# A change to a kernel

A Trainium2 kernel in Tile for eight cores. Each change is traced through the code before it is run; then its result is given, and at the end why.

## The inputs

From the reference program:

~~~python
kernel_name = 'mk_decoder_postln_d1_seqx_r8_305cf8'
~~~

The reference program's inputs, by name, type and shape, before any split over the cores:

~~~text
x: bfloat16 [2, 512, 128]
ctx_1024: bfloat16 [2, 154, 128]
L0_attn_Wq: bfloat16 [128, 128]
L0_attn_Wk: bfloat16 [128, 128]
L0_attn_Wv: bfloat16 [128, 128]
L0_attn_Wo: bfloat16 [128, 128]
L0_attn_bo: bfloat16 [128]
L0_xattn_Wq: bfloat16 [128, 128]
L0_xattn_bq: bfloat16 [128]
L0_xattn_Wk: bfloat16 [128, 128]
L0_xattn_bk: bfloat16 [128]
L0_xattn_Wv: bfloat16 [128, 128]
L0_xattn_bv: bfloat16 [128]
L0_xattn_Wo: bfloat16 [128, 128]
L0_xattn_bo: bfloat16 [128]
L0_ffn_gate_w: bfloat16 [15, 128]
L0_ffn_fc1_w: bfloat16 [15, 256, 128]
L0_ffn_fc1_b: bfloat16 [15, 256]
L0_ffn_geglu_mult: bfloat16 [15, 128]
L0_ffn_fc2_w: bfloat16 [15, 128, 128]
L0_ffn_fc2_b: bfloat16 [15, 128]
L0_ffn_s_fc1_w: bfloat16 [512, 128]
L0_ffn_s_fc1_b: bfloat16 [512]
L0_ffn_s_geglu_mult: bfloat16 [256]
L0_ffn_s_fc2_w: bfloat16 [128, 256]
L0_ffn_s_fc2_b: bfloat16 [128]
~~~

## The kernel

This version passes the check below. Parts that the changes do not touch are left out, as marked.

~~~python
import math
import numpy as np
import ml_dtypes
from concourse import mybir, bass
from concourse.libnrt import PhysicalAddress, get_dma_mask_from_physical, logical_to_physical_core_id
AF = mybir.ActivationFunctionType
OP = mybir.AluOpType
F32 = mybir.dt.float32
BF = mybir.dt.bfloat16
AX = mybir.AxisListType
ET = mybir.EngineType
KT = [26, 58, 90, 122, 154]
GA, GB = (4, 3), (2, 1, 0)
KGW = (154, 90)
KGA, KGB = 308, 270
SW = KGA + KGB + 5 * 256
NEG = -1.0e10
NA, NB = 88, 40
ARR = dict(wk=11.0, x=11.35, wv=11.6, wq=11.95, wk2=12.4, cst=12.8, bk=12.95, ctx=13.0, bv=13.45, wo=13.5, bo=14.0, w1_0=15.0, bq=15.3, wv2=15.2, pc=15.75,
           wo2=15.65, stair=16.0, wq2=15.95, bo2=16.25, w2_0=16.6, gw=16.9, mul=17.4, w1_1=18.3, b1=18.6, w1_2=19.7, b2=20.0, w1_3=20.4, w2_1=22.2, ws2=22.7)
def input_shard_spec():
    return {"x": ("core_a", None, None), "ctx_1024": ("core_a", None, None)}
def _consts():
    bf = ml_dtypes.bfloat16
    p = np.arange(128)
    cen = np.eye(128) - 1.0 / 128
    bd = (p[:, None] // 8 == p[None, :] // 8).astype(np.float64)
    r8 = np.zeros((128, 128))
    r8[:8] = (np.arange(8)[:, None] == p[None, :] % 8)
    cst = np.concatenate([cen, bd, r8], axis=1).astype(bf)
    rs = (p[:, None] % 8 == np.arange(8)[None, :]).astype(np.float64)
    pc = np.zeros((8, 128, 168))
    stair = np.zeros((8, 8, SW))
    for pid in range(8):
        j = pid % 4
        for t in range(5):
            m = rs.copy()
            full = np.full((8, 256), NEG)
            for r in range(8):
                i = 352 + 32 * t + 4 * r + j
                if i < 358:
                    m[:, r] = 0.0
                    full[r, :KT[t]] = 0.0
                else:
                    full[r, :i - 357] = 0.0
            k = 0 if t in GA else 1
            o = KGA * k + KGW[k] * (GA, GB)[k].index(t)
            stair[pid, :, o:o + KGW[k]] = full[:, :KGW[k]]
            o = KGA + KGB + 256 * t
            stair[pid, :, o:o + 256] = full
            i = (GA + GB).index(t)
            pc[pid, :, 8 * i:8 * i + 8] = m
        for q in range(128):
            pc[pid, :, 40 + q] = 1.0 if 4 * q + j < 358 else 0.0
    return cst, pc.astype(bf), stair.astype(bf)
class Op:
    __slots__ = ("e", "alts", "fn", "dur", "preds", "succs", "prio", "ready", "start", "end", "lat", "i", "ps", "done", "bias")
class Plan:
    LAT = {"P": 0.19, "A": 0.15, "D": 0.13, "G": 0.13, "Q": 0.0, "*": 0.15}
    def __init__(self, nbanks):
        self.ops = []
        self.wr = {}
        self.rd = {}
        self.nbanks = nbanks
    def add(self, e, fn, dur, r=(), w=(), at=0.0, bias=0.0):
        o = Op()
        o.alts = [(e, fn, dur / 1000.0)] if isinstance(e, str) else [(e_, f_, d_ / 1000.0) for e_, f_, d_ in e]
        e = o.alts[0][0] if len(o.alts) == 1 else "*"
        o.e, o.fn, o.dur, o.lat, o.i = e, o.alts[0][1], min(a[2] for a in o.alts), self.LAT[e], len(self.ops)
        o.preds, o.succs, o.ready, o.done, o.bias = {}, [], at, False, bias
        o.ps = [t for t in w if isinstance(t, Lazy) and t.psum]
        def dep(q, lat):
            if q is not o:
                o.preds[q] = max(o.preds.get(q, 0.0), lat)
        for t in r:
            for q in self.wr.get(t, ()):
                dep(q, 0.0 if q.e == "P" == e else q.lat)
        for t in w:
            for q in self.wr.get(t, ()):
                dep(q, 0.0 if q.e == e != "*" else q.lat)
            for q in self.rd.get(t, ()):
                dep(q, 0.0 if q.e == e != "*" else q.lat)
        for t in r:
            self.rd.setdefault(t, []).append(o)
        for t in w:
            self.wr.setdefault(t, []).append(o)
        for t in list(r) + list(w):
            if isinstance(t, Lazy) and t.psum:
                t.users.append(o)
        self.ops.append(o)
        return o
    def after(self, o, q, lat=0.0):
        o.preds[q] = max(o.preds.get(q, 0.0), lat)
    def run(self):
# ... lines 95 to 97 left out
        for o in reversed(self.ops):
            o.prio = o.dur + max([l + s.prio for s, l in o.succs], default=0.0) + o.bias
        n = {o: len(o.preds) for o in self.ops}
        free = {e: 8.75 for e in "PADGQ"}
        cand = [o for o in self.ops if n[o] == 0]
        banks = [None] * self.nbanks
        order = []
        def bank_for(o):
            need = [t for t in o.ps if t.bank is None]
            if not need:
                return 0.0, []
            t = need[0]
            opts = []
# ... lines 111 to 157 left out
class Lazy:
    def __init__(self, make, psum=False, spare=0):
        self.make, self.psum, self.spare = make, psum, spare
        self.t, self.bank, self.users = None, None, []
    def __getitem__(self, k):
        if self.t is None:
            self.t = self.make(self)
        return self.t[k]
def kernel(tc, ins, outs):
    nc = tc.nc
    P, A, D, G, S = nc.tensor, nc.scalar, nc.vector, nc.gpsimd, nc.sync
    g = lambda n: ins["L0_" + n]
    cst_np, pc_np, stair_np = _consts()
    cst_d = nc.inline_tensor(cst_np, name="cst_d")
    pc_d = nc.inline_tensor(pc_np, name="pc_d")
    st_d = nc.inline_tensor(stair_np, name="st_d")
    out = outs[0]
    mm, tr = P.matmul, P.transpose
    pl = Plan(7)
    with tc.sbuf_pool(name="sb", bufs=1) as sb, tc.psum_pool(name="ps", bufs=1) as pp:
        def T(shape, name, dt=BF):
            return sb.tile(shape, dt, name=name)
        def PS(shape, name, dt=F32, spare=0):
            return Lazy(lambda s: pp.tile(shape, dt, name=name, tag=f"bank{s.bank}", bufs=1), True, spare)
        def pe(fn, cols, r, w, **k):
            return pl.add("P", fn, cols * 0.55, r, w, **k)
        def act(fn, n, r, w, psum=True, ptr=0, **k):
            return pl.add("A", fn, n / 1.2 + (51 if psum else 93) + 93 * ptr, r, w, **k)
        def dve(fn, n, r, w, mode=1, ptr=0, **k):
            return pl.add("D", fn, 67 + n / (0.96 * mode) + 60 * ptr, r, w, **k)
        def cpy(dst, src, n, r, w, mode=1, **k):
            return pl.add([("A", lambda: A.copy(dst(), src()), n / 1.2 + 51), ("D", lambda: D.tensor_copy(dst(), src()), 67 + n / (0.96 * mode))], None, 0, r, w, **k)
        def pool(fn, dur, r, w, **k):
            return pl.add("G", fn, dur, r, w, **k)
        col = lambda ap: ap.rearrange("(p o) -> p o", o=1)
        row = lambda ap: ap.rearrange("(o f) -> o f", o=1)
        bc = lambda ap, sh: ap.to_broadcast(sh)
        with tc.manual_schedule(engines={ET.PE, ET.Activation, ET.DVE, ET.Pool, ET.SP}):
# ... lines 196 to 216 left out
            def f():
                D.memset(v2[:, 1, :], 0.0)
                D.memset(v2[0:26, 1, 128:129], 1.0)
                D.memset(v2[:, 0, 128:129], 1.0)
                D.memset(k2[:, 154:256], 0.0)
            pl.add("D", f, 160, w=["v2", "k2"], at=10.2)
            def f():
                D.tensor_scalar(out=nid[:], in0=ident, scalar1=-1.0, scalar2=None, op0=OP.mult)
                D.tensor_copy(id32[:], ident[0:NB, 0:NB])
                D.memset(combA[:, 15:16], 1.0)
                D.memset(combB[:, 15:16], 1.0)
            pl.add("D", f, 230, w=["nid", "macomb", "mbcomb"], at=10.4)
            xT = T([128, 512], "xT")
            wv = T([128, 128], "wv"); wq = T([128, 128], "wq"); wo = T([128, 128], "wo")
            wk2 = T([128, 128], "wk2"); wv2 = T([128, 128], "wv2"); wq2 = T([128, 128], "wq2"); wo2 = T([128, 128], "wo2")
            bo = T([128, 1], "bo"); bo2 = T([128, 1], "bo2"); bq = T([128, 1], "bq"); bk = T([128, 1], "bk"); bv = T([128, 1], "bv")
            cst = T([128, 384], "cst"); pc = T([128, 168], "pc"); ctx = T([77, 2, 128], "ctx")
            w1T = T([128, 15, 256], "w1T"); ws1T = T([128, 512], "ws1T"); w2T = T([128, 15, 128], "w2T"); ws2T = T([128, 2, 128], "ws2T")
            f1 = g("ffn_fc1_w"); f2 = g("ffn_fc2_w")
            gw = T([15, 128], "gw"); mul17 = T([17, 128], "mul17"); b2 = T([16, 128], "b2")
            fl = lambda ap: ap.rearrange("p e f -> p (e f)")
            rw = lambda ap: ap.rearrange("e f d -> (e f) d")
            pid_g = G.partition_id()
            S.dma_start_transpose(out=xT[:], in_=ins["x"][0])
            A.dma_start(out=wv[:], in_=g("attn_Wv")[:, :])
            A.dma_start(out=wq[:], in_=g("attn_Wq")[:, :])
            A.preload_act_table_set("natural_log_exp_and_others")
            S.dma_start(out=cst[:], in_=cst_d[:, :])
            S.dma_start(out=ctx[:], in_=ins["ctx_1024"][0].rearrange("(p s) d -> p s d", s=2))
            A.dma_start(out=wk2[:], in_=g("xattn_Wk")[:, :])
            A.dma_start(out=wo[:], in_=g("attn_Wo")[:, :])
            A.dma_start(out=wv2[:], in_=g("xattn_Wv")[:, :])
            for t, n in ((bk, "xattn_bk"), (bv, "xattn_bv"), (bo, "attn_bo"), (bq, "xattn_bq")):
                G.dma_start(out=t[:], in_=col(g(n)))
            G.dma_start(out=pc[:], in_=pc_d[bass.ds(pid_g, 1), :, :].rearrange("a p f -> (a p) f"))
            G.dma_start(out=stair[0:8, :], in_=st_d[bass.ds(pid_g, 1), :, :].rearrange("a p f -> (a p) f"))
            S.dma_start_transpose(out=fl(w1T[:, 0:5]), in_=rw(f1[0:5]))
            S.dma_start(out=wo2[:], in_=g("xattn_Wo")[:, :])
            S.dma_start(out=wq2[:], in_=g("xattn_Wq")[:, :])
            S.dma_start_transpose(out=fl(w2T[:, 0:5]), in_=rw(f2[0:5]))
            S.dma_start_transpose(out=fl(w1T[:, 5:10]), in_=rw(f1[5:10]))
            S.dma_start_transpose(out=fl(w1T[:, 10:15]), in_=rw(f1[10:15]))
            S.dma_start_transpose(out=ws1T[:], in_=g("ffn_s_fc1_w")[:, :])
            S.dma_start_transpose(out=fl(w2T[:, 5:15]), in_=rw(f2[5:15]))
            S.dma_start_transpose(out=ws2T[:], in_=g("ffn_s_fc2_w")[:, :])
            G.dma_start(out=bo2[:], in_=col(g("xattn_bo")))
            G.dma_start(out=gw[:], in_=g("ffn_gate_w")[:, :])
            G.dma_start(out=mul17[0:15, :], in_=g("ffn_geglu_mult")[:, :])
            G.dma_start(out=mul17[15:17, :], in_=g("ffn_s_geglu_mult").rearrange("(u f) -> u f", u=2))
            G.dma_start(out=b1[0:15, :], in_=g("ffn_fc1_b")[:, :])
            G.dma_start(out=b1[15:17, :].rearrange("u (a f) -> u a f", a=2), in_=g("ffn_s_fc1_b").rearrange("(a u f) -> u a f", a=2, u=2))
            G.dma_start(out=b2[0:15, :], in_=g("ffn_fc2_b")[:, :])
            G.dma_start(out=b2[15:16, :], in_=row(g("ffn_s_fc2_b")))
            cen = cst[:, 0:128]; bd = cst[:, 128:256]; r8 = cst[:, 256:384]
            for key, t in ARR.items():
                pl.add("Q", None, 0, w=[key], at=t)
            pl.add("Q", None, 0, w=["A0"], at=12.1)
            pl.add("G", None, 0, w=["G0"], at=17.5)
            wT = T([128, 3, 128], "wT")
            for i, (nm, w) in enumerate((("wk", wk), ("wv", wv), ("wq", wq))):
                wp = PS([128, 128], f"wp{i}", BF)
                pe(lambda w=w, wp=wp: tr(wp[:], w[:], ident), 180, [nm], [wp])
                cpy(lambda i=i: wT[:, i, :], lambda wp=wp: wp[:], 128, [wp] + (["A0"] if i else []), [f"wT{i}"], mode=2)
            xo = xT[:].rearrange("d (p n) -> d n p", n=4)[:, bass.ds(pid_t % 4, 1), :].rearrange("d o p -> d (o p)")
            kp = [PS([128, 256], f"kp{i}") for i in range(2)]
            qp = PS([128, 128], "qp")
            ek = [T([128, 256], f"ek{i}", F32) for i in range(2)]
# ... lines 284 to 286 left out
                def f(i=i):
                    for n in (2 * i, 2 * i + 1):
                        mm(kp[i][:, 128 * (n % 2):128 * (n % 2) + 128], xT[:, 128 * n:128 * n + 128], wT[:, 0, :], start=False, stop=(n % 2 == 1))
# ... lines 290 to 295 left out
                def f(i=i, vp=vp):
                    for n in range(2):
                        mm(vp[:, n, :], xT[:, 128 * (2 * i + n):128 * (2 * i + n) + 128], wT[:, 1, :], start=(n == 0), stop=(n == 1))
# ... lines 299 to 306 left out
            def f():
                for n in range(4):
                    mm(kva[:], phik[n // 2][:, n % 2, :], vaug[:, n, :], start=(n == 0), stop=(n == 3))
            pe(f, 500, ["phik0", "phik1", "vaug0", "vaug1"], [kva])
            ksb = T([128, 128], "ksb"); kvb = T([128, 128], "kvb")
            dve(lambda: D.tensor_tensor(out=ksb[:], in0=bc(kva[:, 128:129], [128, 128]), in1=bd, op=OP.mult), 128, [kva, "cst"], ["ksb"])
            dve(lambda: D.tensor_tensor(out=kvb[:], in0=kva[:, 0:128], in1=bd, op=OP.mult), 128, [kva, "cst"], ["kvb"])
# ... lines 314 to 329 left out
                def f(z=z, n=n, lo=lo, hi=hi):
                    mm(z[:], cen, bc(bo[:], [128, n]), start=True, stop=False)
                    mm(z[:], cen, xo[:, lo:hi], start=False, stop=False)
# ... lines 333 to 347 left out
            def f():
                mm(kkp[:], ident, bc(bk[:], [128, 154]), start=True, stop=False)
                mm(kkp[:], wk2[:], ctxT[:], start=False, stop=True)
# ... lines 351 to 353 left out
            def f():
                mm(vp2[:, 0, :], bc(bv[:], [128, 128]), ident, start=True, stop=False)
                mm(vp2[0:26, 1, :], bc(bv[:], [128, 26]), ident, start=False, stop=False)
                mm(vp2[0:26, 1, :], ctxT[:, 128:154], wv2[:], start=False, stop=False)
                mm(vp2[:, 0, :], ctxT[:, 0:128], wv2[:], start=False, stop=True)
            pe(f, 900, ["ctxT", "wv2", "bv"], [vp2])
            cpy(lambda: v2[:, 0, 0:128], lambda: vp2[:, 0, :], 128, [vp2], ["v2"])
            cpy(lambda: v2[0:26, 1, 0:128], lambda: vp2[0:26, 1, :], 128, [vp2], ["v2"])
            vmp = PS([128, 1], "vmp")
            def f():
                mm(vmp[:], v2[:, 0, 0:128], ones[:, 0:1], start=True, stop=False)
                mm(vmp[:], v2[:, 1, 0:128], ones[:, 0:1], start=False, stop=True)
            pe(f, 80, ["v2"], [vmp])
            vm = T([128, 1], "vm", F32); VM = T([128, 128], "VM")
            dve(lambda: D.tensor_scalar(out=vm[:], in0=vmp[:], scalar1=1.0 / 154, scalar2=None, op0=OP.mult), 1, [vmp], ["vm"])
            dve(lambda: D.tensor_scalar(out=VM[:], in0=pc[:, 40:168], scalar1=vm[:], scalar2=None, op0=OP.mult), 34, ["vm", "pc"], ["VM"])
            wom = T([128, 1], "wom", F32); wo2c = T([128, 128], "wo2c")
            def f():
                D.tensor_reduce(out=wom[:], in_=wo2[:], op=OP.add, axis=AX.X)
                D.tensor_scalar(out=wom[:], in0=wom[:], scalar1=-1.0 / 128, scalar2=None, op0=OP.mult)
            dve(f, 280, ["wo2"], ["wom"])
            dve(lambda: D.tensor_scalar(out=wo2c[:], in0=wo2[:], scalar1=wom[:], scalar2=None, op0=OP.add), 34, ["wom", "wo2"], ["wo2c"])
            z2a = PS([128, NA], "z2a")
            def f():
                mm(z2a[:], cen, bc(bo2[:], [128, NA]), start=True, stop=False)
                mm(z2a[:], wo2c[:], VM[:, 0:NA], start=False, stop=False)
                mm(z2a[:], cen, x1["a"][:], start=False, stop=True)
            pe(f, 264, ["x1a", "wo2c", "VM", "bo2", "cst"], [z2a])
            sq2 = T([128, NA], "sq2"); lv2 = T([128, NA], "lv2", F32); rs2 = T([128, NA], "rs2", F32); x2a = T([128, NA], "x2a")
            va2 = PS([128, NA], "va2")
            act(lambda: A.activation(out=sq2[:], in_=z2a[:], func=AF.Square), NA, [z2a], ["sq2"])
            pe(lambda: mm(va2[:], ovr[:], sq2[:], start=True, stop=True), NA, ["sq2"], [va2])
            act(lambda: A.activation(out=lv2[:], in_=va2[:], func=AF.Ln, bias=1e-5), NA, [va2, "set6"], ["lv2"])
            act(lambda: A.activation(out=rs2[:], in_=lv2[:], func=AF.Exp, scale=-0.5), NA, ["lv2", "set6"], ["rs2"], psum=False)
            dve(lambda: D.tensor_tensor(out=x2a[:], in0=z2a[:], in1=rs2[:], op=OP.mult), NA, [z2a, "rs2"], ["x2a"])
            z1s = T([128, NB], "z1s"); q2 = T([128, NB], "q2"); bqd = T([128, 128], "bqd"); bq32 = T([128, 1], "bq32", F32)
            cpy(lambda: z1s[:], lambda: z1["b"][:], NB, [z1["b"]], ["z1s"])
            q2p = PS([128, NB], "q2p")
            pe(lambda: mm(q2p[:], wq2[:], z1s[:], start=True, stop=True), 40, ["z1s", "wq2"], [q2p])
            dve(lambda: D.tensor_tensor(out=q2[:], in0=q2p[:], in1=rs1["b"][:], op=OP.mult), NB, [q2p, "rs1b"], ["q2"])
            def f():
                D.tensor_copy(bq32[:], bq[:])
                D.tensor_scalar(out=bqd[:], in0=bd, scalar1=bq32[:], scalar2=None, op0=OP.mult)
# ... lines 397 to 402 left out
            PT = [T([128, 3, 128], f"PT{i}") for i in range(2)]
# ... lines 404 to 408 left out
            for k, gr in enumerate((GA, GB)):
# ... lines 410 to 412 left out
                dve(lambda k=k, n=n, t0=t0: D.tensor_tensor(out=qeT[k][:], in0=bc(q2[:, 8 * t0:8 * (t0 + n)].rearrange("p (t o r) -> p t o r", t=n, o=1), [128, n, 16, 8]),
                                                            in1=bc(bd.rearrange("p (o h r) -> p o h r", o=1, h=16), [128, n, 16, 8]), op=OP.mult),
                    128 * n, ["q2", "cst"], [f"qex{k}"], mode=2)
                qx = lambda t, k=k, t0=t0: qeT[k][:, t - t0].rearrange("p h r -> p (h r)")
                so = KGA * k
                def f(k=k, so=so, kw=kw, n=n):
                    mm(lgp[k][:].rearrange("p t k -> p (t k)"), r8, stair[:, so:so + n * kw], start=True, stop=False)
                    mm(lgp[k][:], bqd[:], bc(k2[:, 0:kw].rearrange("p (o k) -> p o k", o=1), [128, n, kw]), start=False, stop=False)
                pe(f, 2 * n * kw, ["stair", "cst", "k2", "bqd", "sq1b"], [lgp[k]])
                def f(k=k, gr=gr, qx=qx, kw=kw):
                    for i, t in enumerate(gr):
                        mm(lgp[k][:, i, :], qx(t), k2[:, 0:kw], start=False, stop=(t == gr[-1]))
                pe(f, n * kw, [f"qex{k}", "k2"], [lgp[k]])
                def f(k=k):
                    for i, (t, c) in enumerate(chk[k]):
                        mm(ptp[k][:, i, :], sF(t, c), r8, start=(i == 0), stop=False)
                    for i, (t, c) in enumerate(chk[k]):
                        mm(ptp[k][:, i, :], k2[:, 128 * c:128 * c + 128], bqd[:], start=False, stop=False)
                pe(f, 768, ["stair", "cst", "k2", "bqd", "sq1b"], [ptp[k]])
                def f(k=k, qx=qx):
                    for i, (t, c) in enumerate(chk[k]):
                        mm(ptp[k][:, i, :], k2[:, 128 * c:128 * c + 128], qx(t), start=False, stop=False)
                pe(f, 384, [f"qex{k}", "k2"], [ptp[k]])
                mx = T([128, n], f"mx{k}")
                dve(lambda k=k, mx=mx: D.tensor_reduce(out=mx[:], in_=lgp[k][:], op=OP.max, axis=AX.X), n * kw, [lgp[k]], [f"mx{k}"])
                def f(k=k, gr=gr, mx=mx):
                    for i, (t, c) in enumerate(chk[k]):
                        q = gr.index(t)
                        mm(ptp[k][:, i, :], bc(mx[:, q:q + 1], [128, 128]), nid[:], start=False, stop=(i == 2))
                pe(f, 384, [f"mx{k}", "nid"], [ptp[k]])
                act(lambda k=k: A.activation(out=PT[k][:], in_=ptp[k][:], func=AF.Exp, scale=sc), 384, [ptp[k], "set6"], [f"PT{k}"])
                def f(k=k):
                    if k == 0:
                        mm(avp[0][:, 0, :], PT[0][:, 0, :], v2[:, 0, :], start=True, stop=False)
                        mm(avp[0][:, 0, :], PT[0][:, 1, :], v2[:, 1, :], start=False, stop=False)
                        mm(avp[0][:, 1, :], PT[0][:, 2, :], v2[:, 0, :], start=False, stop=True)
                    else:
                        for i in range(3):
                            mm(avp[1][:, i, :], PT[1][:, i, :], v2[:, 0, :], start=(i == 0), stop=(i == 2))
# ... lines 452 to 460 left out
                def f(k=k, gr=gr):
                    for i, t in enumerate(gr):
                        mm(atp[:, 8 * t:8 * t + 8], Pm[k][:, i, :], rsl[k][:, i, :], start=(k == 0 and i == 0), stop=(k == 1 and i == 2))
                pe(f, 45 * n, [f"Pm{k}", f"rsl{k}"], [atp])
            cpy(lambda: at[:], lambda: atp[:], NB, [atp], ["at"])
            z2b = PS([NB, 128], "z2b"); z2t = PS([128, NB], "z2t")
            def f():
                mm(z2b[:], bc(bo2[:], [128, NB]), cen, start=True, stop=False)
                mm(z2b[:], x1["b"][:], cen, start=False, stop=False)
                mm(z2b[:], VM[:, NA:128], wo2c[:], start=False, stop=False)
            pe(f, 384, ["x1b", "bo2", "cst", "VM", "wo2c", "PT1"], [z2b])
            def f():
                mm(z2t[:], cen, bc(bo2[:], [128, NB]), start=True, stop=False)
                mm(z2t[:], cen, x1["b"][:], start=False, stop=False)
                mm(z2t[:], wo2c[:], VM[:, NA:128], start=False, stop=False)
            pe(f, 160, ["x1b", "bo2", "cst", "VM", "wo2c", "PT1"], [z2t])
            pe(lambda: mm(z2b[:], at[:], wo2c[:], start=False, stop=True), 128, ["at", "wo2c"], [z2b])
            pe(lambda: mm(z2t[:], wo2c[:], at[:], start=False, stop=True), 40, ["at", "wo2c"], [z2t])
            z2s = T([128, NB], "z2s"); st2 = T([NB, 6], "st2", F32); mv2 = T([NB, 2], "mv2", F32); ve2 = T([NB, 1], "ve2", F32)
            rsb = T([NB, 1], "rsb", F32); x2b = T([128, NB], "x2b")
            dve(lambda: D.bn_stats(st2[:], z2b[:]), 128, [z2b], ["st2"])
            dve(lambda: D.bn_aggr(mv2[:], st2[:]), 8, ["st2"], ["mv2"])
            dve(lambda: D.tensor_scalar(out=ve2[:], in0=mv2[:, 1:2], scalar1=1e-5, scalar2=None, op0=OP.add), 1, ["mv2"], ["ve2"])
# ... lines 484 to 487 left out
            dve(lambda: D.tensor_tensor(out=x2b[:], in0=z2s[:], in1=rbp[:], op=OP.mult), NB, ["z2s", rbp], ["x2b"])
# ... lines 489 to 497 left out
            dve(lambda: D.tensor_copy(gT[:], gtp[:, 0:15]), 15, [gtp], ["gT"])
            w2m = [T([128, n, 128], f"w2m{i}") for i, n in enumerate((5, 5, 5, 2))]
            for i in range(4):
                n = (5, 5, 5, 2)[i]
                srcw = w2T[:, 5 * i:5 * i + n] if i < 3 else ws2T[:]
                for lo, hi in ((0, 2), (2, n)) if n > 2 else ((0, 2),):
                    pool(lambda i=i, lo=lo, hi=hi, srcw=srcw: G.tensor_tensor(
                        out=w2m[i][:, lo:hi], in0=srcw[:, lo:hi], in1=bc(mulT[:, 5 * i + lo:5 * i + hi].rearrange("f (u o) -> f u o", o=1), [128, hi - lo, 128]), op=OP.mult),
                        285 * (hi - lo), [("w2_0", "w2_1", "w2_1", "ws2")[i], "mulT", "G0"], [f"w2m{i}"])
            w2 = lambda u: w2m[u // 5][:, u % 5, :]
            w2key = lambda u: f"w2m{u // 5}"
            def f():
                G.memset(everyA[:], 0.0)
                G.memset(everyB[:], 0.0)
            pl.add("G", f, 2000, r=["w2m0", "w2m1", "w2m2", "w2m3"], w=["every"])
            def gate(x2, xk, n, nm, comb, tanh, gT, gk):
                gp = PS([n, 16], nm + "gp")
                pe(lambda: mm(gp[:, 0:15], x2, gT[:], start=True, stop=True), 40, [xk, gk], [gp])
                m8 = T([n, 8], nm + "m8", F32); lc = T([n, 15], nm + "lc", F32); th = T([n, 15], nm + "th", F32)
                dn = T([n, 15], nm + "dn", F32); rr = T([n, 15], nm + "rr", F32); e = T([n, 15], nm + "e", F32)
                S_ = T([n, 1], nm + "S", F32); cu = T([n, 15], nm + "cu", F32); den = T([n, 1], nm + "den", F32); rd = T([n, 1], nm + "rd", F32)
                dve(lambda: D.max(m8[:], gp[:, 0:15]), 15, [gp], [nm + "m8"])
                dve(lambda: D.tensor_scalar(out=lc[:], in0=gp[:, 0:15], scalar1=m8[:, 0:1], scalar2=None, op0=OP.subtract), 15, [gp, nm + "m8"], [nm + "lc"], ptr=1)
                if tanh:
                    act(lambda: A.activation(out=th[:], in_=lc[:], func=AF.Tanh, scale=rsb[:]), 15, [nm + "lc", "gelu", "rsb"], [nm + "th"], psum=False)
                    dve(lambda: D.tensor_scalar(out=dn[:], in0=th[:], scalar1=-1.0, scalar2=1.0, op0=OP.mult, op1=OP.add), 15, [nm + "th"], [nm + "dn"])
                    dve(lambda: D.reciprocal(rr[:], dn[:]), 90, [nm + "dn"], [nm + "rr"])
                    dve(lambda: D.scalar_tensor_tensor(out=e[:], in0=th[:], scalar=1.0, in1=rr[:], op0=OP.add, op1=OP.mult, accum_out=S_[:]), 15, [nm + "th", nm + "rr"], [nm + "e"])
                else:
                    act(lambda: A.activation(out=e[:], in_=lc[:], func=AF.Exp, accum_out=S_[:]), 15, [nm + "lc", "set6"], [nm + "e"], psum=False, ptr=1)
                dve(lambda: D.scalar_tensor_tensor(out=cu[:], in0=gp[:, 0:15], scalar=m8[:, 2:3], in1=e[:], op0=OP.is_ge, op1=OP.mult, accum_out=den[:]), 15, [gp, nm + "m8", nm + "e"], [nm + "cu"], ptr=1)
                dve(lambda: D.scalar_tensor_tensor(out=den[:], in0=S_[:], scalar=1e-20, in1=den[:], op0=OP.mult, op1=OP.add), 1, [nm + "e", nm + "cu"], [nm + "den"])
                dve(lambda: D.reciprocal(rd[:], den[:]), 8, [nm + "den"], [nm + "rd"])
                dve(lambda: D.tensor_scalar(out=comb[:, 0:15], in0=cu[:], scalar1=rd[:], scalar2=None, op0=OP.mult), 15, [nm + "cu", nm + "rd"], [nm + "comb"], ptr=1)
                ctp2 = PS([16, n], nm + "ctp", BF)
                combT = T([16, n], nm + "cT")
                pe(lambda: tr(ctp2[:], comb[:], ident[0:n, 0:n]), 110, [nm + "comb"], [ctp2])
                cpy(lambda: combT[:], lambda: ctp2[:], n, [ctp2], [nm + "cT"], mode=2)
                return combT
            def moe(x2, xk, n, groups, nm, comb, tanh, mine, pre, poolmul):
                combT = gate(z2s[:], "z2s", n, nm, comb, True, gTh, "gT") if tanh else gate(x2, xk, n, nm, comb, False, gT, "gT")
                z3 = PS([n, 128], nm + "z3")
                def f():
                    mm(z3[:], x2, ident, start=True, stop=False)
                    mm(z3[:], combT[:], b2[:], start=False, stop=False)
                pe(f, 400, [xk, nm + "cT", "b2"], [z3])
                last = groups[-1]
                for (u0, un) in groups:
                    hp = [PS([128, un, n], f"{nm}h{a}_{u0}", spare=1) for a in range(2)]
                    keys = [sorted({w1key[(u, a)] for u in range(u0, u0 + un)}) for a in range(2)]
                    ce = max(0, min(un, 15 - u0))
                    for a in (1, 0):
                        def f(a=a, u0=u0, un=un, hp=hp):
                            mm(hp[a][:], b1[:, 128 * a:128 * a + 128], bc(ident[:, u0:u0 + un].rearrange("k (u o) -> k u o", o=1), [128, un, n]), start=True, stop=False)
                            for u in range(un):
                                mm(hp[a][:, u, :], w1(u0 + u, a), x2, start=False, stop=(u == un - 1))
                        pe(f, 2 * un * n, [xk, "b1"] + keys[a] + (["gelu"] if a == 1 else []), [hp[a]])
                    gl = T([128, un, n], f"{nm}gl{u0}"); a_ = T([128, un, n], f"{nm}a{u0}")
                    act(lambda gl=gl, hp=hp: A.activation(out=gl[:], in_=hp[1][:], func=AF.Gelu), un * n, [hp[1], "gelu"], [f"{nm}gl{u0}"])
                    ak = f"{nm}a{u0}"
                    if ce > 0:
                        cb = PS([128, ce, n], f"{nm}cb{u0}", spare=1)
                        def f(ce=ce, u0=u0, cb=cb):
                            for u in range(ce):
                                mm(cb[:, u, :], bc(comb[:, u0 + u:u0 + u + 1], [n, 128]), ident[0:n, 0:n], start=(u == 0), stop=(u == ce - 1))
                        pe(f, ce * max(n, 60), [nm + "comb"], [cb])
                        t1 = T([128, ce, n], f"{nm}t{u0}")
                        if pre:
                            cs = T([128, ce, n], f"{nm}cs{u0}")
                            cpy(lambda cs=cs: cs[:], lambda cb=cb: cb[:], ce * n, [cb], [f"{nm}cs{u0}"])
                            dve(lambda t1=t1, hp=hp, cs=cs, ce=ce: D.tensor_tensor(out=t1[:], in0=hp[0][:, 0:ce], in1=cs[:], op=OP.mult), ce * n, [hp[0], f"{nm}cs{u0}"], [f"{nm}t{u0}"])
                            if poolmul:
                                pool(lambda t1=t1, gl=gl, a_=a_, ce=ce: G.tensor_tensor(out=a_[:, 0:ce], in0=gl[:, 0:ce], in1=t1[:], op=OP.mult), ce * n * 2.2, [f"{nm}gl{u0}", f"{nm}t{u0}"], [ak])
                            else:
                                dve(lambda t1=t1, gl=gl, a_=a_, ce=ce: D.tensor_tensor(out=a_[:, 0:ce], in0=gl[:, 0:ce], in1=t1[:], op=OP.mult), ce * n, [f"{nm}gl{u0}", f"{nm}t{u0}"], [ak], mode=2)
                        else:
                            dve(lambda t1=t1, gl=gl, hp=hp, ce=ce: D.tensor_tensor(out=t1[:], in0=gl[:, 0:ce], in1=hp[0][:, 0:ce], op=OP.mult), ce * n, [hp[0], f"{nm}gl{u0}"], [f"{nm}t{u0}"])
                            dve(lambda t1=t1, cb=cb, a_=a_, ce=ce: D.tensor_tensor(out=a_[:, 0:ce], in0=t1[:], in1=cb[:], op=OP.mult), ce * n, [cb, f"{nm}t{u0}"], [ak])
                    if ce < un:
                        dve(lambda gl=gl, hp=hp, a_=a_, ce=ce, un=un: D.tensor_tensor(out=a_[:, ce:un], in0=gl[:, ce:un], in1=hp[0][:, ce:un], op=OP.mult), (un - ce) * n, [hp[0], f"{nm}gl{u0}"], [ak])
                    def f(a_=a_, u0=u0, un=un):
                        for u in range(un):
                            mm(z3[:], a_[:, u, :], w2(u0 + u), start=False, stop=(u0 + u == 16))
                    pe(f, 128 * un, [ak] + sorted({w2key(u) for u in range(u0, u0 + un)}), [z3])
                st6 = T([n, 6], nm + "st6", F32); mv = T([n, 2], nm + "mv", F32); r3 = T([n, 1], nm + "r3", F32)
                dve(lambda: D.bn_stats(st6[:], z3[:]), 128, [z3], [nm + "st"])
                dve(lambda: D.bn_aggr(mv[:], st6[:]), 8, [nm + "st"], [nm + "mv"])
                if tanh:
                    l3 = T([n, 1], nm + "l3", F32)
                    act(lambda: A.activation(out=l3[:], in_=mv[:, 1:2], func=AF.Ln, bias=1e-5), 1, [nm + "mv", "set6b"], [nm + "l3"], psum=False)
                    act(lambda: A.activation(out=r3[:], in_=l3[:], func=AF.Exp, scale=-0.5), 1, [nm + "l3", "set6b"], [nm + "r3"], psum=False)
                else:
                    def f():
                        G.tensor_scalar(out=r3[:], in0=mv[:, 1:2], scalar1=1e-5, scalar2=None, op0=OP.add)
                        G.tensor_tensor(out=r3[:], in0=r3[:], in1=mhalf[0:n, :], op=OP.pow)
                    pool(f, 780, [nm + "mv"], [nm + "r3"])
                return dve(lambda: D.tensor_scalar(out=mine[:], in0=z3[:], scalar1=mv[:, 0:1], scalar2=r3[:], op0=OP.subtract, op1=OP.mult), 128, [z3, nm + "mv", nm + "r3"], [nm + "mine"], ptr=2)
            mineA = T([NA, 128], "mineA"); mineB = T([NB, 128], "mineB")
            gelu_ld = pl.add("A", lambda: A.preload_act_table_set("gelu_and_others"), 1283, [], ["gelu"])
            moe(x2a[:], "x2a", NA, [(0, 5), (5, 5), (10, 5), (15, 2)], "ma", combA, False, mineA, True, False)
            n6 = len(pl.ops)
            moe(x2b[:], "x2b", NB, [(0, 8), (8, 9)], "mb", combB, True, mineB, False, False)
            for o in pl.rd.get("set6", []):
                pl.after(gelu_ld, o)
            back = pl.add("A", lambda: A.preload_act_table_set("natural_log_exp_and_others"), 1283, [], [])
            for o in pl.rd.get("gelu", []):
                if o.e == "A":
                    pl.after(back, o)
            for o in pl.rd.get("set6b", []):
                pl.after(o, back)
            order = topo(pl.ops)
            pl.ops = order
            sched = pl.run()
            warm = pp.tile([128, 256], F32, name="warm", tag="warm", bufs=1)
            tprev = 10.4
            for o in sched:
                if o.fn is None:
                    continue
                if o.e == "P":
                    gap = (o.start - tprev) * 1000
                    rate = 0.83 if o.start < 14.0 else 0.53
                    c = int(gap * 0.8 / rate) // 64 * 64 if o.start < 36.0 else 0
                    while c >= 64:
                        k = min(c, 256)
# ... lines 622 to 642 left out
        S.dma_start(out=ov[0:NA], in_=everyA[:].rearrange("p (b n) d -> p b n d", b=2))
        S.dma_start(out=ov[NA:128], in_=everyB[:].rearrange("p (b n) d -> p b n d", b=2))
# ... lines 645 to 650 left out
    out, st = [], [o for o in ops if n[o] == 0]
# ... lines 652 to 661 left out
~~~

## The check

Each version is built for the chip and then run in the instruction-level simulator with its race detector on. The run must end, and the outputs must be finite and agree with the reference within bounds. A version can fail by a data race, a semaphore race, a deadlock, NaN or inf, wrong values, a read of memory that it has not written, or a refusal by the build. The simulator fills memory that was never written with NaN and refuses most reads of bytes that still belong to an earlier tile. Tile gives a tile its slot at its first write; tiles of one tag take their slots in the order in which the code first writes them, while other ready work may be reordered; a deadlock over slots is found when the kernel is built. The race detector takes semaphore waits and drains, with what follows from them, as order. Queue order serves between TensorE's matmuls and transposes, except in the row-tile case below; on another engine it does not order a compute instruction's write after an earlier compute instruction's read, whatever the distance. It also counts as data races, when nothing orders them, two engines on one PSUM bank and 32-partition quadrant, reads included; two matmuls from different row tiles of one tiling mode into one bank and quadrant; and two Pool instructions in which different Q7 cores both read or both write the same 16 partitions, the cores being counted from each operand's start partition. A wait on an engine's compute instruction covers its earlier compute instructions. Most reads of SBUF or PSUM bytes last written under another tensor's name are refused, padding included.

## Change 1, to the kernel above

~~~diff
--- before.py
+++ after.py
@@ -16,8 +16,8 @@
 SW = KGA + KGB + 5 * 256
 NEG = -1.0e10
 NA, NB = 88, 40
-ARR = dict(wk=11.0, x=11.35, wv=11.6, wq=11.95, wk2=12.4, cst=12.8, bk=12.95, ctx=13.0, bv=13.45, wo=13.5, bo=14.0, w1_0=15.0, bq=15.3, wv2=15.2, pc=15.75,
-           wo2=15.65, stair=16.0, wq2=15.95, bo2=16.25, w2_0=16.6, gw=16.9, mul=17.4, w1_1=18.3, b1=18.6, w1_2=19.7, b2=20.0, w1_3=20.4, w2_1=22.2, ws2=22.7)
+ARR = dict(x=11.4, wk=11.4, wv=11.7, wq=12.05, cst=12.4, wk2=12.8, ctx=13.0, wo=13.5, wv2=13.9, stair=14.0, pc=14.3, wq2=14.5, wo2=15.0, bk=12.95, bv=13.45, bo=14.0, bq=14.5, bo2=15.0,
+           w1_0=15.2, w1_1=16.5, w2_0=17.6, gw=15.8, mul=16.7, w1_2=18.8, b1=17.6, b2=18.6, w2_1=20.2, w1_3=21.0, ws2=22.0)
 def input_shard_spec():
     return {"x": ("core_a", None, None), "ctx_1024": ("core_a", None, None)}
 def _consts():
@@ -29,7 +29,7 @@
     r8[:8] = (np.arange(8)[:, None] == p[None, :] % 8)
     cst = np.concatenate([cen, bd, r8], axis=1).astype(bf)
     rs = (p[:, None] % 8 == np.arange(8)[None, :]).astype(np.float64)
-    pc = np.zeros((8, 128, 168))
+    pc = np.zeros((8, 128, 80))
     stair = np.zeros((8, 8, SW))
     for pid in range(8):
         j = pid % 4
@@ -50,8 +50,8 @@
             stair[pid, :, o:o + 256] = full
             i = (GA + GB).index(t)
             pc[pid, :, 8 * i:8 * i + 8] = m
-        for q in range(128):
-            pc[pid, :, 40 + q] = 1.0 if 4 * q + j < 358 else 0.0
+        for q in range(NA, 128):
+            pc[pid, :, 40 + q - NA] = 1.0 if 4 * q + j < 358 else 0.0
     return cst, pc.astype(bf), stair.astype(bf)
 class Op:
     __slots__ = ("e", "alts", "fn", "dur", "preds", "succs", "prio", "ready", "start", "end", "lat", "i", "ps", "done", "bias")
@@ -98,7 +98,7 @@
         for o in reversed(self.ops):
             o.prio = o.dur + max([l + s.prio for s, l in o.succs], default=0.0) + o.bias
         n = {o: len(o.preds) for o in self.ops}
-        free = {e: 8.75 for e in "PADGQ"}
+        free = {"P": 10.4, "A": 8.75, "D": 8.75, "G": 8.75, "Q": 8.75}
         cand = [o for o in self.ops if n[o] == 0]
         banks = [None] * self.nbanks
         order = []
@@ -230,36 +230,33 @@
             wv = T([128, 128], "wv"); wq = T([128, 128], "wq"); wo = T([128, 128], "wo")
             wk2 = T([128, 128], "wk2"); wv2 = T([128, 128], "wv2"); wq2 = T([128, 128], "wq2"); wo2 = T([128, 128], "wo2")
             bo = T([128, 1], "bo"); bo2 = T([128, 1], "bo2"); bq = T([128, 1], "bq"); bk = T([128, 1], "bk"); bv = T([128, 1], "bv")
-            cst = T([128, 384], "cst"); pc = T([128, 168], "pc"); ctx = T([77, 2, 128], "ctx")
+            cst = T([128, 384], "cst"); pc = T([128, 80], "pc"); ctx = T([77, 2, 128], "ctx")
             w1T = T([128, 15, 256], "w1T"); ws1T = T([128, 512], "ws1T"); w2T = T([128, 15, 128], "w2T"); ws2T = T([128, 2, 128], "ws2T")
             f1 = g("ffn_fc1_w"); f2 = g("ffn_fc2_w")
             gw = T([15, 128], "gw"); mul17 = T([17, 128], "mul17"); b2 = T([16, 128], "b2")
             fl = lambda ap: ap.rearrange("p e f -> p (e f)")
             rw = lambda ap: ap.rearrange("e f d -> (e f) d")
-            pid_g = G.partition_id()
             S.dma_start_transpose(out=xT[:], in_=ins["x"][0])
-            A.dma_start(out=wv[:], in_=g("attn_Wv")[:, :])
-            A.dma_start(out=wq[:], in_=g("attn_Wq")[:, :])
+            for t, n in ((wv, "attn_Wv"), (wq, "attn_Wq")):
+                A.dma_start(out=t[:], in_=g(n)[:, :])
             A.preload_act_table_set("natural_log_exp_and_others")
-            S.dma_start(out=cst[:], in_=cst_d[:, :])
-            S.dma_start(out=ctx[:], in_=ins["ctx_1024"][0].rearrange("(p s) d -> p s d", s=2))
+            A.dma_start(out=cst[:], in_=cst_d[:, :])
             A.dma_start(out=wk2[:], in_=g("xattn_Wk")[:, :])
-            A.dma_start(out=wo[:], in_=g("attn_Wo")[:, :])
-            A.dma_start(out=wv2[:], in_=g("xattn_Wv")[:, :])
-            for t, n in ((bk, "xattn_bk"), (bv, "xattn_bv"), (bo, "attn_bo"), (bq, "xattn_bq")):
+            A.dma_start(out=ctx[:], in_=ins["ctx_1024"][0].rearrange("(p s) d -> p s d", s=2))
+            for t, n in ((wo, "attn_Wo"), (wv2, "xattn_Wv"), (wq2, "xattn_Wq"), (wo2, "xattn_Wo")):
+                A.dma_start(out=t[:], in_=g(n)[:, :])
+            pid_s = S.partition_id()
+            S.dma_start(out=stair[0:8, :], in_=st_d[bass.ds(pid_s, 1), :, :].rearrange("a p f -> (a p) f"))
+            S.dma_start(out=pc[:], in_=pc_d[bass.ds(pid_s, 1), :, :].rearrange("a p f -> (a p) f"))
+            S.dma_start_transpose(out=fl(w1T[:, 0:5]), in_=rw(f1[0:5]))
+            S.dma_start_transpose(out=fl(w1T[:, 5:10]), in_=rw(f1[5:10]))
+            S.dma_start_transpose(out=fl(w2T[:, 0:5]), in_=rw(f2[0:5]))
+            S.dma_start_transpose(out=fl(w1T[:, 10:15]), in_=rw(f1[10:15]))
+            S.dma_start_transpose(out=fl(w2T[:, 5:15]), in_=rw(f2[5:15]))
+            S.dma_start_transpose(out=ws1T[:], in_=g("ffn_s_fc1_w")[:, :])
+            S.dma_start_transpose(out=ws2T[:], in_=g("ffn_s_fc2_w")[:, :])
+            for t, n in ((bk, "xattn_bk"), (bv, "xattn_bv"), (bo, "attn_bo"), (bq, "xattn_bq"), (bo2, "xattn_bo")):
                 G.dma_start(out=t[:], in_=col(g(n)))
-            G.dma_start(out=pc[:], in_=pc_d[bass.ds(pid_g, 1), :, :].rearrange("a p f -> (a p) f"))
-            G.dma_start(out=stair[0:8, :], in_=st_d[bass.ds(pid_g, 1), :, :].rearrange("a p f -> (a p) f"))
-            S.dma_start_transpose(out=fl(w1T[:, 0:5]), in_=rw(f1[0:5]))
-            S.dma_start(out=wo2[:], in_=g("xattn_Wo")[:, :])
-            S.dma_start(out=wq2[:], in_=g("xattn_Wq")[:, :])
-            S.dma_start_transpose(out=fl(w2T[:, 0:5]), in_=rw(f2[0:5]))
-            S.dma_start_transpose(out=fl(w1T[:, 5:10]), in_=rw(f1[5:10]))
-            S.dma_start_transpose(out=fl(w1T[:, 10:15]), in_=rw(f1[10:15]))
-            S.dma_start_transpose(out=ws1T[:], in_=g("ffn_s_fc1_w")[:, :])
-            S.dma_start_transpose(out=fl(w2T[:, 5:15]), in_=rw(f2[5:15]))
-            S.dma_start_transpose(out=ws2T[:], in_=g("ffn_s_fc2_w")[:, :])
-            G.dma_start(out=bo2[:], in_=col(g("xattn_bo")))
             G.dma_start(out=gw[:], in_=g("ffn_gate_w")[:, :])
             G.dma_start(out=mul17[0:15, :], in_=g("ffn_geglu_mult")[:, :])
             G.dma_start(out=mul17[15:17, :], in_=g("ffn_s_geglu_mult").rearrange("(u f) -> u f", u=2))
@@ -270,7 +267,7 @@
             cen = cst[:, 0:128]; bd = cst[:, 128:256]; r8 = cst[:, 256:384]
             for key, t in ARR.items():
                 pl.add("Q", None, 0, w=[key], at=t)
-            pl.add("Q", None, 0, w=["A0"], at=12.1)
+            pl.add("Q", None, 0, w=["A0"], at=12.5)
             pl.add("G", None, 0, w=["G0"], at=17.5)
             wT = T([128, 3, 128], "wT")
             for i, (nm, w) in enumerate((("wk", wk), ("wv", wv), ("wq", wq))):
@@ -364,9 +361,10 @@
                 mm(vmp[:], v2[:, 0, 0:128], ones[:, 0:1], start=True, stop=False)
                 mm(vmp[:], v2[:, 1, 0:128], ones[:, 0:1], start=False, stop=True)
             pe(f, 80, ["v2"], [vmp])
-            vm = T([128, 1], "vm", F32); VM = T([128, 128], "VM")
+            vm = T([128, 1], "vm", F32); VM = T([128, NB], "VM"); vmb = T([128, 1], "vmb")
             dve(lambda: D.tensor_scalar(out=vm[:], in0=vmp[:], scalar1=1.0 / 154, scalar2=None, op0=OP.mult), 1, [vmp], ["vm"])
-            dve(lambda: D.tensor_scalar(out=VM[:], in0=pc[:, 40:168], scalar1=vm[:], scalar2=None, op0=OP.mult), 34, ["vm", "pc"], ["VM"])
+            act(lambda: A.activation(out=vmb[:], in_=vmp[:], func=AF.Copy, scale=1.0 / 154), 1, [vmp], ["vmb"])
+            dve(lambda: D.tensor_scalar(out=VM[:], in0=pc[:, 40:80], scalar1=vm[:], scalar2=None, op0=OP.mult), 34, ["vm", "pc"], ["VM"])
             wom = T([128, 1], "wom", F32); wo2c = T([128, 128], "wo2c")
             def f():
                 D.tensor_reduce(out=wom[:], in_=wo2[:], op=OP.add, axis=AX.X)
@@ -376,13 +374,18 @@
             z2a = PS([128, NA], "z2a")
             def f():
                 mm(z2a[:], cen, bc(bo2[:], [128, NA]), start=True, stop=False)
-                mm(z2a[:], wo2c[:], VM[:, 0:NA], start=False, stop=False)
-                mm(z2a[:], cen, x1["a"][:], start=False, stop=True)
-            pe(f, 264, ["x1a", "wo2c", "VM", "bo2", "cst"], [z2a])
+                mm(z2a[:], wo2c[:], bc(vmb[:], [128, NA]), start=False, stop=False)
+            pe(f, 176, ["wo2c", "vmb", "bo2", "cst", "lv1a"], [z2a])
+            pe(lambda: mm(z2a[:], cen, x1["a"][:], start=False, stop=True), 88, ["x1a", "cst"], [z2a])
+            z2as = T([128, NA], "z2as"); lvt = T([NA, 1], "lvt", F32); rst = T([NA, 1], "rst", F32); vtp = PS([NA, 1], "vtp")
+            cpy(lambda: z2as[:], lambda: z2a[:], NA, [z2a], ["z2as"])
             sq2 = T([128, NA], "sq2"); lv2 = T([128, NA], "lv2", F32); rs2 = T([128, NA], "rs2", F32); x2a = T([128, NA], "x2a")
             va2 = PS([128, NA], "va2")
             act(lambda: A.activation(out=sq2[:], in_=z2a[:], func=AF.Square), NA, [z2a], ["sq2"])
             pe(lambda: mm(va2[:], ovr[:], sq2[:], start=True, stop=True), NA, ["sq2"], [va2])
+            pe(lambda: mm(vtp[:], sq2[:], ovr[:, 0:1], start=True, stop=True), 40, ["sq2"], [vtp])
+            act(lambda: A.activation(out=lvt[:], in_=vtp[:], func=AF.Ln, bias=1e-5), 1, [vtp, "set6"], ["lvt"])
+            act(lambda: A.activation(out=rst[:], in_=lvt[:], func=AF.Exp, scale=-0.5), 1, ["lvt", "set6"], ["rst"], psum=False)
             act(lambda: A.activation(out=lv2[:], in_=va2[:], func=AF.Ln, bias=1e-5), NA, [va2, "set6"], ["lv2"])
             act(lambda: A.activation(out=rs2[:], in_=lv2[:], func=AF.Exp, scale=-0.5), NA, ["lv2", "set6"], ["rs2"], psum=False)
             dve(lambda: D.tensor_tensor(out=x2a[:], in0=z2a[:], in1=rs2[:], op=OP.mult), NA, [z2a, "rs2"], ["x2a"])
@@ -418,7 +421,7 @@
                 def f(k=k, so=so, kw=kw, n=n):
                     mm(lgp[k][:].rearrange("p t k -> p (t k)"), r8, stair[:, so:so + n * kw], start=True, stop=False)
                     mm(lgp[k][:], bqd[:], bc(k2[:, 0:kw].rearrange("p (o k) -> p o k", o=1), [128, n, kw]), start=False, stop=False)
-                pe(f, 2 * n * kw, ["stair", "cst", "k2", "bqd", "sq1b"], [lgp[k]])
+                pe(f, 2 * n * kw, ["stair", "cst", "k2", "bqd", "ksb"], [lgp[k]])
                 def f(k=k, gr=gr, qx=qx, kw=kw):
                     for i, t in enumerate(gr):
                         mm(lgp[k][:, i, :], qx(t), k2[:, 0:kw], start=False, stop=(t == gr[-1]))
@@ -428,7 +431,7 @@
                         mm(ptp[k][:, i, :], sF(t, c), r8, start=(i == 0), stop=False)
                     for i, (t, c) in enumerate(chk[k]):
                         mm(ptp[k][:, i, :], k2[:, 128 * c:128 * c + 128], bqd[:], start=False, stop=False)
-                pe(f, 768, ["stair", "cst", "k2", "bqd", "sq1b"], [ptp[k]])
+                pe(f, 768, ["stair", "cst", "k2", "bqd", "ksb"], [ptp[k]])
                 def f(k=k, qx=qx):
                     for i, (t, c) in enumerate(chk[k]):
                         mm(ptp[k][:, i, :], k2[:, 128 * c:128 * c + 128], qx(t), start=False, stop=False)
@@ -467,12 +470,12 @@
             def f():
                 mm(z2b[:], bc(bo2[:], [128, NB]), cen, start=True, stop=False)
                 mm(z2b[:], x1["b"][:], cen, start=False, stop=False)
-                mm(z2b[:], VM[:, NA:128], wo2c[:], start=False, stop=False)
+                mm(z2b[:], VM[:], wo2c[:], start=False, stop=False)
             pe(f, 384, ["x1b", "bo2", "cst", "VM", "wo2c", "PT1"], [z2b])
             def f():
                 mm(z2t[:], cen, bc(bo2[:], [128, NB]), start=True, stop=False)
                 mm(z2t[:], cen, x1["b"][:], start=False, stop=False)
-                mm(z2t[:], wo2c[:], VM[:, NA:128], start=False, stop=False)
+                mm(z2t[:], wo2c[:], VM[:], start=False, stop=False)
             pe(f, 160, ["x1b", "bo2", "cst", "VM", "wo2c", "PT1"], [z2t])
             pe(lambda: mm(z2b[:], at[:], wo2c[:], start=False, stop=True), 128, ["at", "wo2c"], [z2b])
             pe(lambda: mm(z2t[:], wo2c[:], at[:], start=False, stop=True), 40, ["at", "wo2c"], [z2t])
@@ -509,8 +512,8 @@
             def f():
                 G.memset(everyA[:], 0.0)
                 G.memset(everyB[:], 0.0)
-            pl.add("G", f, 2000, r=["w2m0", "w2m1", "w2m2", "w2m3"], w=["every"])
-            def gate(x2, xk, n, nm, comb, tanh, gT, gk):
+            pl.add("G", f, 2000, r=["w2_1", "w1_3", "ws2"], w=["every"])
+            def gate(x2, xk, n, nm, comb, tanh, gT, gk, rst, rk):
                 gp = PS([n, 16], nm + "gp")
                 pe(lambda: mm(gp[:, 0:15], x2, gT[:], start=True, stop=True), 40, [xk, gk], [gp])
                 m8 = T([n, 8], nm + "m8", F32); lc = T([n, 15], nm + "lc", F32); th = T([n, 15], nm + "th", F32)
@@ -519,12 +522,12 @@
                 dve(lambda: D.max(m8[:], gp[:, 0:15]), 15, [gp], [nm + "m8"])
                 dve(lambda: D.tensor_scalar(out=lc[:], in0=gp[:, 0:15], scalar1=m8[:, 0:1], scalar2=None, op0=OP.subtract), 15, [gp, nm + "m8"], [nm + "lc"], ptr=1)
                 if tanh:
-                    act(lambda: A.activation(out=th[:], in_=lc[:], func=AF.Tanh, scale=rsb[:]), 15, [nm + "lc", "gelu", "rsb"], [nm + "th"], psum=False)
+                    act(lambda: A.activation(out=th[:], in_=lc[:], func=AF.Tanh, scale=rst[:]), 15, [nm + "lc", "gelu", rk], [nm + "th"], psum=False)
                     dve(lambda: D.tensor_scalar(out=dn[:], in0=th[:], scalar1=-1.0, scalar2=1.0, op0=OP.mult, op1=OP.add), 15, [nm + "th"], [nm + "dn"])
                     dve(lambda: D.reciprocal(rr[:], dn[:]), 90, [nm + "dn"], [nm + "rr"])
                     dve(lambda: D.scalar_tensor_tensor(out=e[:], in0=th[:], scalar=1.0, in1=rr[:], op0=OP.add, op1=OP.mult, accum_out=S_[:]), 15, [nm + "th", nm + "rr"], [nm + "e"])
                 else:
-                    act(lambda: A.activation(out=e[:], in_=lc[:], func=AF.Exp, accum_out=S_[:]), 15, [nm + "lc", "set6"], [nm + "e"], psum=False, ptr=1)
+                    act(lambda: A.activation(out=e[:], in_=lc[:], func=AF.Exp, scale=rst[:], accum_out=S_[:]), 15, [nm + "lc", "set6", rk], [nm + "e"], psum=False, ptr=1)
                 dve(lambda: D.scalar_tensor_tensor(out=cu[:], in0=gp[:, 0:15], scalar=m8[:, 2:3], in1=e[:], op0=OP.is_ge, op1=OP.mult, accum_out=den[:]), 15, [gp, nm + "m8", nm + "e"], [nm + "cu"], ptr=1)
                 dve(lambda: D.scalar_tensor_tensor(out=den[:], in0=S_[:], scalar=1e-20, in1=den[:], op0=OP.mult, op1=OP.add), 1, [nm + "e", nm + "cu"], [nm + "den"])
                 dve(lambda: D.reciprocal(rd[:], den[:]), 8, [nm + "den"], [nm + "rd"])
@@ -535,12 +538,12 @@
                 cpy(lambda: combT[:], lambda: ctp2[:], n, [ctp2], [nm + "cT"], mode=2)
                 return combT
             def moe(x2, xk, n, groups, nm, comb, tanh, mine, pre, poolmul):
-                combT = gate(z2s[:], "z2s", n, nm, comb, True, gTh, "gT") if tanh else gate(x2, xk, n, nm, comb, False, gT, "gT")
-                z3 = PS([n, 128], nm + "z3")
+                combT = gate(z2s[:], "z2s", n, nm, comb, True, gTh, "gT", rsb, "rsb") if tanh else gate(z2as[:], "z2as", n, nm, comb, False, gT, "gT", rst, "rst")
+                z3 = PS([128, n], nm + "z3")
                 def f():
-                    mm(z3[:], x2, ident, start=True, stop=False)
-                    mm(z3[:], combT[:], b2[:], start=False, stop=False)
-                pe(f, 400, [xk, nm + "cT", "b2"], [z3])
+                    mm(z3[:], ident, x2, start=True, stop=False)
+                    mm(z3[:], b2[:], combT[:], start=False, stop=False)
+                pe(f, 2 * n + 40, [xk, nm + "cT", "b2"], [z3])
                 last = groups[-1]
                 for (u0, un) in groups:
                     hp = [PS([128, un, n], f"{nm}h{a}_{u0}", spare=1) for a in range(2)]
@@ -577,10 +580,13 @@
                         dve(lambda gl=gl, hp=hp, a_=a_, ce=ce, un=un: D.tensor_tensor(out=a_[:, ce:un], in0=gl[:, ce:un], in1=hp[0][:, ce:un], op=OP.mult), (un - ce) * n, [hp[0], f"{nm}gl{u0}"], [ak])
                     def f(a_=a_, u0=u0, un=un):
                         for u in range(un):
-                            mm(z3[:], a_[:, u, :], w2(u0 + u), start=False, stop=(u0 + u == 16))
-                    pe(f, 128 * un, [ak] + sorted({w2key(u) for u in range(u0, u0 + un)}), [z3])
+                            mm(z3[:], w2(u0 + u), a_[:, u, :], start=False, stop=(u0 + u == 16))
+                    pe(f, n * un + 20, [ak] + sorted({w2key(u) for u in range(u0, u0 + un)}), [z3])
                 st6 = T([n, 6], nm + "st6", F32); mv = T([n, 2], nm + "mv", F32); r3 = T([n, 1], nm + "r3", F32)
-                dve(lambda: D.bn_stats(st6[:], z3[:]), 128, [z3], [nm + "st"])
+                z3s = T([128, n], nm + "z3s"); z3p = PS([n, 128], nm + "z3p", BF)
+                cpy(lambda: z3s[:], lambda: z3[:], n, [z3], [nm + "z3s"])
+                pe(lambda: tr(z3p[:], z3s[:], ident), 128, [nm + "z3s"], [z3p])
+                dve(lambda: D.bn_stats(st6[:], z3p[:]), 128, [z3p], [nm + "st"])
                 dve(lambda: D.bn_aggr(mv[:], st6[:]), 8, [nm + "st"], [nm + "mv"])
                 if tanh:
                     l3 = T([n, 1], nm + "l3", F32)
@@ -591,7 +597,7 @@
                         G.tensor_scalar(out=r3[:], in0=mv[:, 1:2], scalar1=1e-5, scalar2=None, op0=OP.add)
                         G.tensor_tensor(out=r3[:], in0=r3[:], in1=mhalf[0:n, :], op=OP.pow)
                     pool(f, 780, [nm + "mv"], [nm + "r3"])
-                return dve(lambda: D.tensor_scalar(out=mine[:], in0=z3[:], scalar1=mv[:, 0:1], scalar2=r3[:], op0=OP.subtract, op1=OP.mult), 128, [z3, nm + "mv", nm + "r3"], [nm + "mine"], ptr=2)
+                return dve(lambda: D.tensor_scalar(out=mine[:], in0=z3p[:], scalar1=mv[:, 0:1], scalar2=r3[:], op0=OP.subtract, op1=OP.mult), 128, [z3p, nm + "mv", nm + "r3"], [nm + "mine"], ptr=2)
             mineA = T([NA, 128], "mineA"); mineB = T([NB, 128], "mineB")
             gelu_ld = pl.add("A", lambda: A.preload_act_table_set("gelu_and_others"), 1283, [], ["gelu"])
             moe(x2a[:], "x2a", NA, [(0, 5), (5, 5), (10, 5), (15, 2)], "ma", combA, False, mineA, True, False)
@@ -609,7 +615,7 @@
             pl.ops = order
             sched = pl.run()
             warm = pp.tile([128, 256], F32, name="warm", tag="warm", bufs=1)
-            tprev = 10.4
+            tprev = 10.45
             for o in sched:
                 if o.fn is None:
                     continue
~~~

### Trace

1. Hunks in order.
 - `ARR` gets new arrival times.
 - `pc_np` shrinks from 168 to 80 columns, and the mask loop covers `range(NA, 128)`.
 - The planner's `free` for P becomes 10.4.
 - The `pc` tile shrinks. The DMA block is rearranged: `pid_g` goes, `pid_s` comes, and `stair` and `pc` load on SP.
 - `A0` moves to 12.5.
 - `VM` becomes `[128, NB]`, and `vmb` is new.
 - The `z2a` chain is split. `z2as`, `vtp`, `lvt` and `rst` are new.
 - Two gating keys change from `sq1b` to `ksb`.
 - The `VM` slices in `z2b` and `z2t` follow the new shape.
 - The `every` memset is gated on arrival keys.
 - `gate` gains `rst, rk`.
 - `z3` becomes `[128, n]`, with `z3s` and the PSUM tile `z3p` added. `tprev` is 10.45.

2. `ARR` keys: does any reader lose its key? All 29 names are on both sides: x, wk, wv, wq, cst, wk2, ctx, wo, wv2, stair, pc, wq2, wo2, bk, bv, bo, bq, bo2, w1_0 to w1_3, w2_0, w2_1, gw, mul, b1, b2, ws2. These ops have `fn` None, and the emission loop skips them. They shape the planned order only; data order comes from Tile's dependency tracking on the real tiles.

3. Mask columns. The old mask at q = 0 to 87 is `4*q + j < 358`, whose largest left side is 4·87+3 = 351, so it is always 1.0 there. A plain broadcast of `vmb` therefore equals the old `VM[:, 0:NA]`. For q = 88 the new index is 40, for q = 108 it is 60, for q = 127 it is 79. The width is 80 and the reader takes `pc[:, 40:80]`, which is 40 = NB columns. The old `VM[:, NA:128]` is now `VM[:]`, 40 columns. The mask product is intact.

4. DMA block: does each tile still get its bytes?
 - A carries wv, wq, cst, wk2, ctx, wo, wv2, wq2, wo2.
 - SP carries x, stair, pc and the seven weight transposes.
 - Pool carries bk, bv, bo, bq, bo2 and the rest.
 - `wk` and the `stair` tile are set up in the left-out lines. Any fill of `stair` rows 8 to 127 precedes the DMA in program order, and Tile gives the cross-engine wait.

 The Trainium skill warns that transposes on two descriptor streams corrupt each other silently. Every printed transpose is still on SP, and the others are plain copies, which it says need nothing.

5. `pid_s = S.partition_id()` is made before its two uses and feeds the same `bass.ds(..., 1)` form that Pool used. The source is DRAM `[8, 8, SW]` or `[8, 128, 80]`, and the results have shapes `[8, SW]` and `[128, 80]`. No printed line still names `pid_g`. Whether left-out lines name it is not visible, and the verdict does not rest on that.

6. `vmb`: `A.activation(out=vmb[:], in_=vmp[:], func=AF.Copy, scale=1.0 / 154)` reads PSUM `[128,1]` fp32 and writes SBUF bf16, which is legal for ScalarE. DVE also reads `vmp` for `vm`. Two engines reading one bank could collide, but Tile serializes same-bank accesses of two engines. `bc(vmb[:], [128, NA])` is a moving operand of the same kind as `bc(bo2[:], ...)`.

7. Split `z2a`. The first op issues bo2 with `start=True`, then vmb with `start=False`; the second issues x1 with `stop=True`. `add` makes the second depend on the first through `self.wr[z2a]`. Can another group clear the bits in between? `z2a` owns its bank under its `bank{}` tag, and a later tile of that tag waits for its release. The sum survives the gap. The `lv1a` key only delays the first op.

8. Row statistics. `mm(vtp[:], sq2[:], ovr[:, 0:1])` has stationary `[128, 88]` and moving `[128, 1]`, so the output is `[88, 1]`: each token's variance, on partitions. `lvt` and `rst` are fp32 `[88, 1]`, and both read `set6`. The loop `pl.after(gelu_ld, o)` thus puts them before the gelu table load. The function set is right for Ln and Exp.

9. Gate A now takes `z2as`, the unscaled `z2a`, and applies `scale=rst[:]` in Exp. Does this change the choice? A positive factor per row keeps the order that `is_ge` against `m8[:, 2:3]` uses. The exponent is rst·(gp − max), which equals the difference of the scaled logits, and it is at most 0, so there is no overflow. Tile B gets `rsb, "rsb"`, as before. `rk` adds the planner dependency. `lc` and `rst` both sit on 88 partitions from 0. Bf16 rounding of `z2as` is of the size of the old rounding of `x2a`.

10. Transposed `z3`:
 - ident `[128,128]` with x2 `[128,n]` gives `[128,n]`.
 - `b2` `[16,128]` with `combT` `[16,n]` gives `[128,n]`.
 - `w2(u)` `[128 f,128 d]` with `a_[:, u, :]` `[128,n]` gives d by n.

 For tile A: u = 0 adds w2m0 slot 0, u = 7 adds w2m1 slot 2, u = 16 adds w2m3 slot 1 and stops. For tile B, groups (0,8) and (8,9) end at u = 16 as well. Only the ident matmul has `start=True`. The algebra is the transpose of the old sum.

11. `z3s` is bf16 `[128,n]`. `tr(z3p[:], z3s[:], ident)` writes bf16 `[n,128]`: the Trainium skill has transposes write the input dtype, and 128 is an even, unit-step run, so the paired half-words land in place. VectorE may read bf16 from PSUM. All `[n,128]` is written before `bn_stats`, and the last `tensor_scalar` reads the same `z3p`. The cost is one bf16 rounding ahead of the normalisation, under half a percent per element.

12. Gating: `ksb` is written earlier than `lgp` and `ptp` are added, so the lookup finds it. Those banks may open sooner, and `vtp` and two `z3p` are new, against seven planner banks. Can the plan run out? `bank_for` and `run` are left out in part, so this stays unresolved. A plan that completes gives one order in which each tag's tiles follow in turn.

13. `every` memset: it now reads `w2_1`, `w1_3`, `ws2` and may go earlier on Pool. Nothing printed writes `everyA` or `everyB` before it; the exchange is left out, and the final stores still read them after. An earlier zero fill narrows no printed order. `G0` is unchanged.

14. Warm matmuls: the first gap starts at 10.45 with P free from 10.4; c only counts filler. SBUF growth is under a KiB per partition, while `pc` and `VM` shrink.

15. Weighing: no printed line yields a certain fault. The riskiest new access is the bf16 `z3p` round trip, closed by matching dtype, shape and full write. What remains is bank pressure in the plan and the left-out exchange. The forecast is a pass.

Verdict before the run: it passes the check (chance of passing: 78 in 100).

### Result

The version passed the check.

## Why change 1 passed

A near version read memory that it had not written, or went out of bounds:

~~~text
concourse.bass_interp.WorkerFailure: Worker process crashed during simulation: 1 (exit code 1), 3 (exit code 1), 4 (exit code 1), 5 (exit code 1), 6 (exit code 1), 8 (exit code 1)
Worker 1 raised RuntimeError: Attempt to read data for sbuf tensor sq2_221 (id: 78) accessed memory that's uninitialized
(The other workers' errors are in this exception's `raised`, and on stderr.)
~~~

From that version to this one:

~~~diff
--- before.py
+++ after.py
@@ -380,11 +380,11 @@
             z2as = T([128, NA], "z2as"); lvt = T([NA, 1], "lvt", F32); rst = T([NA, 1], "rst", F32); vtp = PS([NA, 1], "vtp")
             cpy(lambda: z2as[:], lambda: z2a[:], NA, [z2a], ["z2as"])
-            pe(lambda: mm(vtp[:], sq2[:], ovr[:, 0:1], start=True, stop=True), 40, ["sq2"], [vtp])
-            act(lambda: A.activation(out=lvt[:], in_=vtp[:], func=AF.Ln, bias=1e-5), 1, [vtp, "set6"], ["lvt"])
-            act(lambda: A.activation(out=rst[:], in_=lvt[:], func=AF.Exp, scale=-0.5), 1, ["lvt", "set6"], ["rst"], psum=False)
             sq2 = T([128, NA], "sq2"); lv2 = T([128, NA], "lv2", F32); rs2 = T([128, NA], "rs2", F32); x2a = T([128, NA], "x2a")
             va2 = PS([128, NA], "va2")
             act(lambda: A.activation(out=sq2[:], in_=z2a[:], func=AF.Square), NA, [z2a], ["sq2"])
             pe(lambda: mm(va2[:], ovr[:], sq2[:], start=True, stop=True), NA, ["sq2"], [va2])
+            pe(lambda: mm(vtp[:], sq2[:], ovr[:, 0:1], start=True, stop=True), 40, ["sq2"], [vtp])
+            act(lambda: A.activation(out=lvt[:], in_=vtp[:], func=AF.Ln, bias=1e-5), 1, [vtp, "set6"], ["lvt"])
+            act(lambda: A.activation(out=rst[:], in_=lvt[:], func=AF.Exp, scale=-0.5), 1, ["lvt", "set6"], ["rst"], psum=False)
             act(lambda: A.activation(out=lv2[:], in_=va2[:], func=AF.Ln, bias=1e-5), NA, [va2, "set6"], ["lv2"])
             act(lambda: A.activation(out=rs2[:], in_=lv2[:], func=AF.Exp, scale=-0.5), NA, ["lv2", "set6"], ["rs2"], psum=False)
~~~

The near version breaks at the new row-variance read, `mm(vtp[:], sq2[:], ovr[:, 0:1], ...)`. The deciding rule is in the code: `Plan.add` gives a reader only the writers already registered, `for q in self.wr.get(t, ())`, so the order of `add` calls fixes which side of a write a read falls on.

Here the call follows `act(... out=sq2[:], in_=z2a[:], func=AF.Square ..., ["sq2"])`, so `self.wr["sq2"]` holds that op and the matmul becomes its successor. The next two calls chain through `vtp` and `"lvt"`.

In the near version the three calls stand above the Square. `self.wr` has no `"sq2"`, so the matmul gets no predecessor for the only input that its call lists. Worse, the Square then meets the read in `self.rd.get(t, ())` and is ordered after it: the plan makes the read come first. The lambda finds the tile at emission, so Python raises no name error. Tile has no earlier write of `sq2` to wait for, and the simulator reports that `sq2_221` "accessed memory that's uninitialized". The message names the tensor; the reading matmul is the `vtp` one, as it is the only `sq2` reader that moved, and the other printed reader, the `va2` matmul, is added after the Square in both versions.

On a chip. No chip run of this version is shown, and a pass in the simulator leaves that open.

The trace in hindsight. The forecast was right. Step 8 came nearest to the deciding place: it checked the shapes and the `set6` ordering of `vtp`, `lvt` and `rst`, but never asked whether the Square's write of `sq2` is added before the matmul that reads it. Step 12 applied exactly that lookup, to `ksb` only, and step 15 named `z3p` as the riskiest access instead.

Steps 5, 12 and 13 rested partly on left-out lines. The pass settles them for the simulator: no left-out line breaks on the removed `pid_g`, the plan finds banks for `vtp` and two `z3p`, and the earlier `every` memset does not disturb the exchange.

To carry over. When operations are added to a planner that records dependencies in call order, check for each new read that the call registering its writer comes earlier; a late-bound lambda will hide the mistake from Python, and the planner will order the write after the read.
